# A change to a kernel

A Trainium2 kernel in Tile for eight cores. Each change is traced through the code before it is run; then its result is given, and at the end why.

## The reference

~~~python
import numpy as np
import jax
import jax.numpy as jnp
def _softmax(x, axis=-1):
    return jax.nn.softmax(x, axis=axis)
def _gelu(x):
    return jax.nn.gelu(x, approximate=True)
def _silu(x):
    return jax.nn.silu(x)
def _sigmoid(x):
    return jax.nn.sigmoid(x)
def _layernorm(x, axis=-1, eps=1e-05):
    m = jnp.mean(x, axis=axis, keepdims=True)
    v = jnp.var(x, axis=axis, keepdims=True)
    return (x - m) / jnp.sqrt(v + eps)
def _scatter_add(tgt, idx, src, axis=0):
    return tgt.at[idx].add(src)
def _segment_sum(src, seg, n):
    return jax.ops.segment_sum(src, seg, n)
kernel_name = 'mk_seq_preln_d1_jaxref_r8_e00280'
def setup_float32(seed: int=0):
    np.random.seed(seed)
    _w = jnp.asarray
    def _L0_attn_setup():
        import jax, jax.numpy as jnp
        import numpy as np
        D_MODEL = 128
        N_HEADS = 16
        D_HEAD = D_MODEL // N_HEADS
        RPE_HIDDEN = 32
        def _rpe_bias(T, w1, b1, w2, b2):
            pos = jnp.arange(T, dtype=jnp.float32)
            rel = pos[:, None] - pos[None, :]
            rel = jnp.sign(rel) * jnp.log1p(jnp.abs(rel))
            h = jax.nn.relu(rel[..., None] * w1[0] + b1)
            bias = h @ w2 + b2
            return jnp.transpose(bias, (2, 0, 1))
        key = jax.random.key(0)
        ks = jax.random.split(key, 8)
        B, T = (2, 256)
        s = lambda fan_in: 1.0 / np.sqrt(fan_in)
        return {'x': jax.random.normal(ks[0], (B, T, D_MODEL), dtype=jnp.float32), 'w_qkv': jax.random.uniform(ks[1], (D_MODEL, 3 * D_MODEL), jnp.float32, -s(D_MODEL), s(D_MODEL)), 'b_qkv': jnp.zeros((3 * D_MODEL,), jnp.float32), 'w_out': jax.random.uniform(ks[2], (D_MODEL, D_MODEL), jnp.float32, -s(D_MODEL), s(D_MODEL)), 'b_out': jnp.zeros((D_MODEL,), jnp.float32), 'w1_rpe': jax.random.uniform(ks[3], (1, RPE_HIDDEN), jnp.float32, -1.0, 1.0), 'b1_rpe': jax.random.uniform(ks[4], (RPE_HIDDEN,), jnp.float32, -1.0, 1.0), 'w2_rpe': jax.random.uniform(ks[5], (RPE_HIDDEN, N_HEADS), jnp.float32, -s(RPE_HIDDEN), s(RPE_HIDDEN)), 'b2_rpe': jnp.zeros((N_HEADS,), jnp.float32)}
    _L0_attn_in = _L0_attn_setup()
    def _L0_ffn_setup():
        import jax, jax.numpy as jnp
        import numpy as np
        TOP_K = 2
        key = jax.random.key(0)
        k0, k1, k2, k3, k4 = jax.random.split(key, 5)
        B, S, D, H, E = (4, 256, 128, 256, 8)
        x = jax.random.normal(k0, (B, S, D), dtype=jnp.float32)
        router_w = jax.random.normal(k1, (E, D), dtype=jnp.float32) * D ** (-0.5)
        w_gate = jax.random.normal(k2, (E, D, H), dtype=jnp.float32) * D ** (-0.5)
        w_up = jax.random.normal(k3, (E, D, H), dtype=jnp.float32) * D ** (-0.5)
        w_down = jax.random.normal(k4, (E, H, D), dtype=jnp.float32) * H ** (-0.5)
        return {'x': x, 'router_w': router_w, 'w_gate': w_gate, 'w_up': w_up, 'w_down': w_down}
    _L0_ffn_in = _L0_ffn_setup()
    _d = {'L0_attn_x': _L0_attn_in['x'], 'L0_attn_w_qkv': _L0_attn_in['w_qkv'], 'L0_attn_b_qkv': _L0_attn_in['b_qkv'], 'L0_attn_w_out': _L0_attn_in['w_out'], 'L0_attn_b_out': _L0_attn_in['b_out'], 'L0_attn_w1_rpe': _L0_attn_in['w1_rpe'], 'L0_attn_b1_rpe': _L0_attn_in['b1_rpe'], 'L0_attn_w2_rpe': _L0_attn_in['w2_rpe'], 'L0_attn_b2_rpe': _L0_attn_in['b2_rpe'], 'L0_ffn_router_w': _L0_ffn_in['router_w'], 'L0_ffn_w_gate': _L0_ffn_in['w_gate'], 'L0_ffn_w_up': _L0_ffn_in['w_up'], 'L0_ffn_w_down': _L0_ffn_in['w_down']}
    _x0 = _d['L0_attn_x']
    _d['L0_attn_x'] = jax.random.normal(jax.random.fold_in(jax.random.key(0), 1), (4, 1024, 128), dtype=_x0.dtype)
    del _x0
    return _d
def reference_float32(L0_attn_x, L0_attn_w_qkv, L0_attn_b_qkv, L0_attn_w_out, L0_attn_b_out, L0_attn_w1_rpe, L0_attn_b1_rpe, L0_attn_w2_rpe, L0_attn_b2_rpe, L0_ffn_router_w, L0_ffn_w_gate, L0_ffn_w_up, L0_ffn_w_down):
    def _L0_attn_ref(x, w_qkv, b_qkv, w_out, b_out, w1_rpe, b1_rpe, w2_rpe, b2_rpe):
        import jax, jax.numpy as jnp
        import numpy as np
        D_MODEL = 128
        N_HEADS = 16
        D_HEAD = D_MODEL // N_HEADS
        RPE_HIDDEN = 32
        def _rpe_bias(T, w1, b1, w2, b2):
            pos = jnp.arange(T, dtype=jnp.float32)
            rel = pos[:, None] - pos[None, :]
            rel = jnp.sign(rel) * jnp.log1p(jnp.abs(rel))
            h = jax.nn.relu(rel[..., None] * w1[0] + b1)
            bias = h @ w2 + b2
            return jnp.transpose(bias, (2, 0, 1))
        B, T, C = x.shape
        qkv = x @ w_qkv + b_qkv
        q, k, v = jnp.split(qkv, 3, axis=-1)
        def heads(t):
            return jnp.transpose(t.reshape(B, T, N_HEADS, D_HEAD), (0, 2, 1, 3))
        q, k, v = (heads(q), heads(k), heads(v))
        scores = jnp.einsum('bhtd,bhsd->bhts', q, k) / np.sqrt(D_HEAD)
        scores = scores + _rpe_bias(T, w1_rpe, b1_rpe, w2_rpe, b2_rpe)[None]
        attn = jax.nn.softmax(scores, axis=-1)
        out = jnp.einsum('bhts,bhsd->bhtd', attn, v)
        out = jnp.transpose(out, (0, 2, 1, 3)).reshape(B, T, C)
        return out @ w_out + b_out
    def _L0_ffn_ref(x, router_w, w_gate, w_up, w_down):
        import jax, jax.numpy as jnp
        import numpy as np
        TOP_K = 2
        B, S, D = x.shape
        E = router_w.shape[0]
        xt = x.reshape(-1, D)
        logits = xt @ router_w.T
        topk_vals, topk_idx = jax.lax.top_k(logits, TOP_K)
        g = jax.nn.sigmoid(topk_vals)
        g = g / (g.sum(axis=-1, keepdims=True) + 1e-10)
        out = jnp.zeros_like(xt)
        for e in range(E):
            ge = jnp.sum(jnp.where(topk_idx == e, g, jnp.zeros_like(g)), axis=-1)
            h = jax.nn.silu(xt @ w_gate[e]) * (xt @ w_up[e])
            out = out + ge[:, None] * (h @ w_down[e])
        return out.reshape(B, S, D)
    x = L0_attn_x
    x = x + _L0_attn_ref(_layernorm(x, axis=-1), L0_attn_w_qkv, L0_attn_b_qkv, L0_attn_w_out, L0_attn_b_out, L0_attn_w1_rpe, L0_attn_b1_rpe, L0_attn_w2_rpe, L0_attn_b2_rpe)
    x = x + _L0_ffn_ref(_layernorm(x, axis=-1), L0_ffn_router_w, L0_ffn_w_gate, L0_ffn_w_up, L0_ffn_w_down)
    return x
_drawn_inputs = setup_float32
def setup_float32(seed=0):
    import zlib
    import numpy as np
    out = dict(_drawn_inputs(seed))
    spreads = {'L0_attn_b_qkv': (0.0, 0.1), 'L0_attn_b_out': (0.0, 0.1), 'L0_attn_b2_rpe': (0.0, 0.8)}
    factors = {'L0_attn_b1_rpe': 5.084}
    for name, (base, spread) in spreads.items():
        noise = np.random.default_rng([zlib.crc32(name.encode()), seed]).standard_normal(out[name].shape)
        drawn = base * np.exp(spread * noise) if base else spread * noise
        out[name] = jnp.asarray(drawn.astype(out[name].dtype))
    for name, factor in factors.items():
        out[name] = (out[name] * factor).astype(out[name].dtype)
    return out
def setup_inputs():
    return {k: jnp.asarray(v).astype(jnp.bfloat16) for k, v in setup_float32(0).items()}
def reference(**inputs):
    out = reference_float32(**{k: v.astype(jnp.float32) for k, v in inputs.items()})
    return jax.tree.map(lambda v: v.astype(jnp.bfloat16), out)
~~~

## The kernel

This version passes the check below. Parts that the changes do not touch are left out, as marked.

~~~python
import contextlib
import numpy as np
import concourse.bass as bass
from concourse import mybir
F32 = mybir.dt.float32
BF16 = mybir.dt.bfloat16
U32 = mybir.dt.uint32
ACT = mybir.ActivationFunctionType
ALU = mybir.AluOpType
ET = mybir.EngineType
H = 16
COPY01 = (5, 6, 7)
ON_POOL01 = ()
ON_POOL23 = ()
KEPT = 4
LMAX = float(np.log1p(1023.0))
POOL_UNITS = (16, 26, 29, 33, 35, 48, 50, 52, 54, 56)
POOL_AV = (19, 29, 33, 36, 38, 52, 54, 56, 58, 60)
TR = 896
NW = 640
def input_shard_spec():
    return {}
def _bf16(a):
    import ml_dtypes
    return np.asarray(a, np.float32).astype(ml_dtypes.bfloat16)
def _consts(nc):
    def grp(off):
        r = np.concatenate([np.arange(NW) + off, np.arange(NW) + 512 + off]).astype(np.float32)
        rel = (np.sign(r) * np.log1p(np.abs(r))).astype(np.float32)
        return np.repeat(rel.reshape(2, 1, NW), 32, axis=1).reshape(64, NW)
# ... lines 31 to 36 left out
    pack = np.concatenate(
        [np.eye(128, dtype=np.float32), hm, np.tile(np.arange(8, dtype=np.float32), (128, 1))], axis=1
# ... lines 39 to 47 left out
def _rep(ap, n):
    return bass.AP(ap.tensor, ap.offset, [[0, n]] + [list(d) for d in ap.ap])
def kernel(tc, ins, outs):
# ... lines 51 to 55 left out
    fr_d = nc.dram_tensor("fr", [16, 2048], F32)
    eg_d = [nc.dram_tensor("eg0", [32, NW], BF16), nc.dram_tensor("eg1", [32, NW], BF16)]
    with contextlib.ExitStack() as es:
        cst = es.enter_context(tc.tile_pool(name="cst", bufs=1))
        wk = es.enter_context(tc.tile_pool(name="wk", bufs=3))
        pp = es.enter_context(tc.tile_pool(name="pp", bufs=16))
        pq = es.enter_context(tc.tile_pool(name="pq", bufs=4))
        ps = es.enter_context(tc.tile_pool(name="ps", bufs=3, space=bass.MemoryType.PSUM))
        pm = es.enter_context(tc.tile_pool(name="pm", bufs=1, space=bass.MemoryType.PSUM))
        po = es.enter_context(tc.tile_pool(name="po", bufs=1, space=bass.MemoryType.PSUM))
        mano = es.enter_context(contextlib.ExitStack())
        mano.enter_context(tc.manual_schedule(engines={ET.DVE, ET.Pool, ET.SP}))
        def psS(dtype=F32):
            return ps.tile([128, 1024 if dtype == F32 else 2048], dtype, tag="S", name="S")
        def psM(dtype=F32):
            return pm.tile([128, 512 if dtype == F32 else 1024], dtype, tag="M", name="M")
        def ct(shape, dtype, name):
            return cst.tile(shape, dtype, name=name)
# ... lines 74 to 82 left out
        def load_x(row, n0, n1):
            nc.sync.dma_start(
                out=xt[:, n0:n1, :],
                in_=xf[bass.ds(row, 128 * (n1 - n0)), :].rearrange("(n p) c -> p n c", p=128),
            )
# ... lines 88 to 117 left out
        hm01 = ct([128, H, 128], BF16, "hm01")
        nc.gpsimd.dma_start(out=hcol[:], in_=heads_d[:, :])
        nc.gpsimd.dma_start(out=identbj[:, 0:256], in_=identb_d[:, 0:256])
        nc.gpsimd.dma_start(out=w2c[:], in_=_rep(ins["L0_attn_w2_rpe"][:, :], 4))
        warmp = ct([1, 2], F32, "warmp")
        nc.gpsimd.tensor_tensor(out=warmp[:], in0=warm[:], in1=warm[:], op=ALU.pow)
        nhalf = ct([128, 8], F32, "nhalf")
        nc.vector.memset(nhalf[:], -0.5)
# ... lines 126 to 140 left out
        def rpe_weights():
            for c in range(4):
                s = slice(32 * c, 32 * c + 32)
                nc.vector.tensor_copy(out=w2b[s, c % 2, :], in_=w2c[s, :])
            nc.vector.tensor_copy(out=b2f[:], in_=b2c[:])
            nc.gpsimd.tensor_copy(out=w2h[:], in_=w2b[:])
        hid = ct([128, NW], F32, "hid")
        egs = [ct([32, NW], BF16, "egs0"), ct([32, NW], BF16, "egs1")]
        tab = [ct([128, H, TR], BF16, "tab0"), ct([128, H, TR], BF16, "tab1")]
        def bias_hid(reg, rel):
            s = slice(64 * reg, 64 * reg + 64)
            nc.scalar.activation(out=hid[s, :], in_=rel, func=ACT.Relu, scale=w1f[s, :], bias=b1f[s, :])
        def bias_hid1():
            s = slice(64, 128)
            nc.gpsimd.tensor_scalar(
                out=hid[s, :], in0=relt[s, :], scalar1=w1f[s, :], scalar2=b1f[s, :], op0=ALU.mult, op1=ALU.add
            )
            nc.gpsimd.tensor_scalar(out=hid[s, :], in0=hid[s, :], scalar1=0.0, scalar2=None, op0=ALU.max)
        def bias_mm0(f, a, b):
            for c in range(a, b):
                nc.tensor.matmul(
                    out=f[0:32, 128 * c : 128 * c + 128],
                    lhsT=w2b[0:64].rearrange("p a b -> p (a b)"),
                    rhs=hid[0:64, 128 * c : 128 * c + 128],
                    start=True,
                    stop=True,
                )
        hhi = ct([128, NW], BF16, "hhi")
        hlo = ct([128, NW], BF16, "hlo")
        def bias_split():
            s = slice(64, 128)
            nc.gpsimd.tensor_copy(out=hhi[s, :], in_=hid[s, :])
            nc.gpsimd.tensor_tensor(out=hlo[s, :], in0=hid[s, :], in1=hhi[s, :], op=ALU.subtract)
        def bias_mm_split(a, b):
            s = slice(64, 128)
            f = psM()
            for i, hh in enumerate((hhi, hlo)):
                nc.tensor.matmul(
                    out=f[0:32, 0 : b - a],
                    lhsT=w2h[s].rearrange("p a b -> p (a b)"),
                    rhs=hh[s, a:b],
                    start=(i == 0),
                    stop=(i == 1),
                )
            return f
        def bias_exp(reg, f, a=0, b=NW):
            nc.scalar.activation(out=egs[reg][:, a:b], in_=f[0:32, 0 : b - a], func=ACT.Exp, bias=b2f[:])
        def bias_out(reg):
            (nc.sync, nc.scalar)[reg].dma_start(out=eg_d[reg][:, :], in_=egs[reg][:])
        def table(reg, c0, c1, h0=0, h1=H):
            g = c0 // 512
            src = eg_d[reg][16 * g + h0 : 16 * g + h1, c0 - 512 * g : c1 - 512 * g]
            src = bass.AP(src.tensor, src.offset, [[1, 128]] + [list(d) for d in src.ap])
            nc.sync.dma_start(out=tab[reg][:, h0:h1, c0:c1], in_=src)
# ... lines 195 to 200 left out
        def ln_st(a, b):
            for n in range(a, b):
                nc.vector.bn_stats(out=st[:, n, :], in_=xt[:, n, :])
        def ln_mv(a, b):
            for n in range(a, b):
                nc.vector.bn_aggr(out=mv[:, n, :], in_=st[:, n, :])
        def ln_bn(a, b):
            ln_st(a, b)
            ln_mv(a, b)
        def ln_rstd(a, b):
            nc.vector.tensor_scalar(
                out=ve[:, a:b], in0=mv[:, a:b, 1], scalar1=1e-5, scalar2=None, op0=ALU.add
            )
            nc.gpsimd.tensor_tensor(out=rstd[:, a:b], in0=ve[:, a:b], in1=nhalf[:, a:b], op=ALU.pow)
        def ln_apply(a, b, eng=None):
            for n in range(a, b):
                (eng or nc.vector).tensor_scalar(
                    out=xn[:, n, :],
                    in0=xt[:, n, :],
                    scalar1=mv[:, n, 0:1],
                    scalar2=rstd[:, n : n + 1],
                    op0=ALU.subtract,
                    op1=ALU.mult,
                )
        def ln_transpose(a, b):
            tp = psM(BF16)
            for n in range(a, b):
                nc.tensor.transpose(out=tp[:, 128 * (n - a) : 128 * (n - a) + 128], in_=xn[:, n, :], identity=identj)
            return tp
        KT = ct([128, 1024], BF16, "KT")
# ... lines 231 to 234 left out
        def mm_k(ps_, a, b):
            nc.tensor.matmul(out=ps_, lhsT=wqkv[:, 128:256], rhs=xnT[:, 128 * a : 128 * b], start=True, stop=True)
        def mm_q(ps_, a, b):
            nc.tensor.matmul(out=ps_, lhsT=wqkv[:, 0:128], rhs=xnT[:, 128 * a : 128 * b], start=True, stop=True)
        def mm_v(ps_, a, b):
            for n in range(a, b):
                nc.tensor.matmul(
                    out=ps_[:, 128 * (n - a) : 128 * (n - a) + 128],
                    lhsT=xnT[:, 128 * n : 128 * n + 128],
                    rhs=wqkv[:, 256:384],
                    start=True,
                    stop=True,
                )
# ... lines 248 to 264 left out
        def ev_v(ps_, a, b):
            nc.vector.tensor_copy(
                out=vaug[:, a:b, :, 0:8].rearrange("p n h d -> p (n h) d"),
                in_=ps_.rearrange("p (m d) -> p m d", d=8),
            )
        def heads_mask(o):
            h = slice(8 * o, 8 * o + 8)
            src = hcol[:, h].rearrange("p (h c) -> p h c", c=1).to_broadcast([128, 8, 128])
            nc.scalar.copy(out=hm01[:, h, :], in_=src)
        def q_mask(o, qt, eng=None):
            h = slice(8 * o, 8 * o + 8)
            q = qT[:, 128 * qt : 128 * qt + 128].rearrange("p (o c) -> p o c", o=1)
            (eng or nc.vector).tensor_tensor(
                out=qexp[:, h, qt, :], in0=q.to_broadcast([128, 8, 128]), in1=hm01[:, h, :], op=ALU.mult
            )
# ... lines 280 to 282 left out
        def kb_of(kp_, k):
            return (3, 7)[kp_ // 2] - 2 * (kp_ % 2) - k
        def unit_qk(qt, kp_, k, o):
            S = psS()
            kb = kb_of(kp_, k)
            for i in range(2):
                nc.tensor.matmul(
                    out=S[:, 512 * i : 512 * i + 512],
                    lhsT=KT[:, 128 * kb : 128 * kb + 128],
                    rhs=qexp[:, 8 * o + 4 * i : 8 * o + 4 * i + 4, qt, :],
                    start=True,
                    stop=True,
                )
            return S
        def unit_exp(qt, kp_, k, o, S):
            P = pp.tile([128, 8, 128], BF16, tag="P", name="P")
            nc.scalar.activation(out=P[:], in_=S[:], func=ACT.Exp, scale=float(1.0 / np.sqrt(8.0)))
            pend_mul.append(((qt, kp_, k, o), P))
        def do_mul(pool=False):
            key, P = pend_mul.pop(-1 if pool else 0)
            qt, kp_, k, o = key
            c0 = 128 * (qt + 2 * (kp_ % 2) + k)
            (nc.gpsimd if pool else nc.vector).tensor_tensor(
                out=P[:], in0=P[:], in1=tab[kp_ // 2][:, 8 * o : 8 * o + 8, c0 : c0 + 128], op=ALU.mult
            )
            (pend_pool if pool else pend_av).append((key, P))
        av_count = {}
        def do_av(pend=None):
            (qt, kp_, k, o), P2 = (pend or pend_av).pop(0)
            if qt not in O_tiles:
                O_tiles[qt] = po.tile([128, H, 9], F32, tag="O", name="O")
                av_count[qt] = 0
            O = O_tiles[qt]
            for hh in range(8):
                h = 8 * o + hh
                nc.tensor.matmul(
                    out=O[:, h, :],
                    lhsT=P2[:, hh, :],
                    rhs=vaug[:, kb_of(kp_, k), h, :],
                    start=(av_count[qt] == 0 and hh == 0),
                    stop=(av_count[qt] >= 14),
                    skip_group_check=True,
                )
            av_count[qt] += 1
            if av_count[qt] == 16:
                norm(O_tiles.pop(qt), onp[:, qt, :].rearrange("p (h d) -> p h d", h=H))
                if qt % 2:
                    gens.append(head(qt - 1, onp[:, qt - 1 : qt + 1, :], xtb[:, qt - 1 : qt + 1, :], qt == 3))
                    if qt == 1:
                        head01.append(gens[-1])
        onp = ct([128, 4, 128], BF16, "onp")
        x2s = ct([128, 4, 128], F32, "x2s")
        x2h = ct([128, 4, 2, 128], BF16, "x2h")
        xTb = ct([128, 4, 128], BF16, "xTb")
        xg = ct([128, 8, 4, 128], BF16, "xg")
        def norm(O, on):
            rec = wk.tile([128, H], F32, name="rec")
            nc.vector.reciprocal(out=rec[:], in_=O[:, :, 8])
            nc.vector.tensor_tensor(
                out=on,
                in0=O[:, :, 0:8],
                in1=rec[:].rearrange("p (h o) -> p h o", o=1).to_broadcast([128, H, 8]),
                op=ALU.mult,
            )
        def head(q, on, xres, last):
            cp = nc.scalar.copy if last else nc.vector.tensor_copy
            two = lambda ap: ap.rearrange("p (n c) -> p n c", n=2)
            t1 = psM(BF16)
            for j in range(2):
                nc.tensor.transpose(out=t1[:, 128 * j : 128 * j + 128], in_=on[:, j, :], identity=identb)
            yield
            onT = wk.tile([128, 256], BF16, name="onT")
            cp(out=onT[:], in_=t1[:, 0:256])
            yp = psM()
            for j in range(2):
                o_ = yp[:, 128 * j : 128 * j + 128]
                nc.tensor.matmul(out=o_, lhsT=onT[:, 128 * j : 128 * j + 128], rhs=wout[:], start=True, stop=True)
            yield
            x2 = x2s[:, q : q + 2, :]
            nc.vector.tensor_tensor(out=x2, in0=two(yp[:, 0:256]), in1=xres, op=ALU.add)
            st2 = wk.tile([128, 2, 6], F32, name="st2")
            mv2 = wk.tile([128, 2, 2], F32, name="mv2")
            for j in range(2):
                nc.vector.bn_stats(out=st2[:, j, :], in_=x2s[:, q + j, :])
                nc.vector.bn_aggr(out=mv2[:, j, :], in_=st2[:, j, :])
            rs2 = wk.tile([128, 2], F32, name="rs2")
            ve2 = wk.tile([128, 2], F32, name="ve2")
            nc.vector.tensor_scalar(out=ve2[:], in0=mv2[:, :, 1], scalar1=1e-5, scalar2=None, op0=ALU.add)
            nc.gpsimd.tensor_tensor(out=rs2[:], in0=ve2[:], in1=nhalf[:, 0:2], op=ALU.pow)
            yield
            xn2 = wk.tile([128, 2, 128], F32, name="xn2")
            t2 = psM()
            for j in range(2):
                nc.vector.tensor_scalar(
                    out=xn2[:, j, :],
                    in0=x2s[:, q + j, :],
                    scalar1=mv2[:, j, 0:1],
                    scalar2=rs2[:, j : j + 1],
                    op0=ALU.subtract,
                    op1=ALU.mult,
                )
                nc.tensor.transpose(out=t2[:, 128 * j : 128 * j + 128], in_=xn2[:, j, :], identity=identf)
            yield
            xTf = wk.tile([128, 256], F32, name="xTf")
            cp(out=xTf[:], in_=t2[:, 0:256])
            if last:
                nc.vector.tensor_copy(out=xTb[:, q : q + 2, :], in_=two(t2[:, 0:256]))
            else:
                nc.gpsimd.tensor_copy(out=xTb[:, q : q + 2, :], in_=two(xTf[:]))
            lp = t2[:, 256:512] if last else psM()
            for j in range(2):
                nc.tensor.matmul(
                    out=lp[:, 8 * j : 8 * j + 8],
                    lhsT=pairs(xTf[:], j) if last else xTf[:, 128 * j : 128 * j + 128],
                    rhs=rwf[:],
                    start=True,
                    stop=True,
                )
            yield
            lg = lp
            if not last:
                lg = wk.tile([128, 16], F32, name="lg")
                nc.vector.tensor_copy(out=lg[:], in_=lp[:, 0:16])
            mx = wk.tile([128, 2, 8], F32, name="mx")
            ix = wk.tile([128, 2, 8], U32, name="ix")
            for j in range(2):
                nc.vector.max(out=mx[:, j, :], in_=lg[:, 8 * j : 8 * j + 8])
            for j in range(2):
                nc.vector.max_index(out=ix[:, j, :], in_max=mx[:, j, :], in_values=lg[:, 8 * j : 8 * j + 8])
            ex = wk.tile([128, 2, 2], F32, name="ex")
            nc.gpsimd.tensor_tensor(out=ex[:], in0=inve[:], in1=mx[:, :, 0:2], op=ALU.pow)
            ixf = wk.tile([128, 2, 2], F32, name="ixf")
            nc.vector.tensor_copy(out=ixf[:], in_=ix[:, :, 0:2])
            e0 = wk.tile([128, 2, 2, 8], F32, name="e0")
            nc.vector.tensor_tensor(
                out=e0[:].rearrange("p n k e -> p (n k) e"),
                in0=iota8.rearrange("p (o e) -> p o e", o=1).to_broadcast([128, 4, 8]),
                in1=ixf[:].rearrange("p n (k o) -> p (n k) o", o=1).to_broadcast([128, 4, 8]),
                op=ALU.is_equal,
            )
            yield 0
            sg = wk.tile([128, 2, 2], F32, name="sg")
            sm = wk.tile([128, 2, 1], F32, name="sm")
            nc.vector.tensor_scalar(out=sg[:], in0=ex[:], scalar1=1.0, scalar2=None, op0=ALU.add)
            nc.vector.reciprocal(out=sg[:], in_=sg[:])
            nc.vector.scalar_tensor_tensor(
                out=sm[:], in0=sg[:, :, 0:1], scalar=1e-10, in1=sg[:, :, 1:2], op0=ALU.add, op1=ALU.add
            )
            nc.vector.reciprocal(out=sm[:], in_=sm[:])
            nc.vector.tensor_tensor(out=sg[:], in0=sg[:], in1=sm[:].to_broadcast([128, 2, 2]), op=ALU.mult)
            nc.vector.tensor_tensor(
                out=e0[:].rearrange("p n k e -> p (n k) e"),
                in0=e0[:].rearrange("p n k e -> p (n k) e"),
                in1=sg[:].rearrange("p n (k o) -> p (n k) o", o=1).to_broadcast([128, 4, 8]),
                op=ALU.mult,
            )
            ge = wk.tile([128, 2, 8], F32 if last else BF16, name="ge32" if last else "ge")
            nc.vector.tensor_tensor(out=ge[:], in0=e0[:, :, 0, :], in1=e0[:, :, 1, :], op=ALU.add)
            if last:
                gsb.append(ge)
                yield 1
            def gates(gb, half_, j):
                for i in range(4):
                    nc.tensor.matmul(
                        out=gb[:, 128 * i : 128 * i + 128],
                        lhsT=ge[:, j, 4 * half_ + i : 4 * half_ + i + 1].to_broadcast([128, 128]),
                        rhs=identb,
                        start=True,
                        stop=True,
                    )
            def gated(gb, half_, j, via=False):
                if via:
                    gs = wk.tile([128, 512], BF16, name="gsb")
                    nc.scalar.copy(out=gs[:], in_=gb[:, 0:512])
                    gb = gs
                nc.vector.tensor_tensor(
                    out=xg[:, 4 * half_ : 4 * half_ + 4, q + j, :],
                    in0=gb[:, 0:512].rearrange("p (e t) -> p e t", e=4),
                    in1=xTb[:, q + j : q + j + 1, :].to_broadcast([128, 4, 128]),
                    op=ALU.mult,
                )
            def residual():
                nc.gpsimd.tensor_copy(out=x2h[:, q : q + 2, 0, :], in_=x2s[:, q : q + 2, :])
                nc.gpsimd.tensor_tensor(
                    out=x2h[:, q : q + 2, 1, :],
                    in0=x2s[:, q : q + 2, :],
                    in1=x2h[:, q : q + 2, 0, :],
                    op=ALU.subtract,
                )
            if last:
                residual()
                return
            for half_ in range(2):
                for j in range(2):
                    gb = psM()
                    gates(gb, half_, j)
                    yield
                    gated(gb, half_, j)
            residual()
        def pairs(ap, b):
            return ap.rearrange("p (m b) -> p b m", b=2)[:, b, :]
        u01 = ct([128, KEPT, 512], BF16, "u01")
        def up(out, q, e):
            for k in range(2):
                nc.tensor.matmul(
                    out=out[:, 256 * k : 256 * k + 256],
                    lhsT=wu[:, e, 128 * k : 128 * k + 128],
                    rhs=xg[:, e, q : q + 2, :].rearrange("p n t -> p (n t)"),
                    start=True,
                    stop=True,
                )
        def ups(q=0):
            for e in range(KEPT):
                ub = psM()
                up(ub, q, e)
                yield
                nc.vector.tensor_copy(out=u01[:, e, :], in_=ub[:])
        def silus(q, i):
            g = psS()
            for jj in range(4):
                nc.tensor.matmul(
                    out=g[:, 256 * jj : 256 * jj + 256],
                    lhsT=wg[:, 2 * i + jj // 2, 128 * (jj % 2) : 128 * (jj % 2) + 128],
                    rhs=xTb[:, q : q + 2, :].rearrange("p n t -> p (n t)"),
                    start=True,
                    stop=True,
                )
            th = pp.tile([128, 2, 512], BF16, tag="P", name="th")
            nc.scalar.activation(out=th[:].rearrange("p a b -> p (a b)"), in_=g[:], func=ACT.Silu)
            return th
        def tail23(Y, gsb, copies):
            cnt = [0]
            def acc(lhsT, rhs, out_, last):
                nc.tensor.matmul(
                    out=out_, lhsT=lhsT, rhs=rhs, start=(cnt[0] == 0), stop=last, skip_group_check=True
                )
                cnt[0] += 1
            def residual_in():
                for j in range(2):
                    for hl in range(2):
                        w = identbj[:, (384, 256)[j] : (384, 256)[j] + 256]
                        for b in range(2):
                            acc(pairs(w, b), x2h[:, 2 + j, hl, :], Y[:, 128 * b : 128 * b + 128], False)
            pend = []
            def weigh():
                i, y_ = pend.pop(0)
                for c in range(2):
                    zs = pq.tile([128, 2, 128], BF16, tag="gsb%d" % c, name="zs")
                    e = 2 * i + c
                    eng = "aaaaaaav"[e]
                    yc = y_[:, 256 * c : 256 * c + 256].rearrange("p (b t) -> p b t", b=2)
                    if eng == "a":
                        for b in range(2):
                            nc.scalar.activation(
                                out=zs[:, b, :], in_=yc[:, b, :], func=ACT.Copy, scale=ge[:, b, e : e + 1]
                            )
                    else:
                        (nc.vector if eng == "v" else nc.gpsimd).tensor_tensor(
                            out=zs[:],
                            in0=yc,
                            in1=ge[:, :, e : e + 1].to_broadcast([128, 2, 128]),
                            op=ALU.mult,
                        )
                    acc(identb, zs[:].rearrange("p b t -> p (b t)"), Y[:, 0:256], e == 7)
            gth = {}
            gub = {}
            def g(i):
                gth[i] = silus(2, i)
            def u(i):
                gub[i] = psS()
                for c in range(2):
                    for k in range(2):
                        nc.tensor.matmul(
                            out=gub[i][:, 512 * c + 256 * k : 512 * c + 256 * k + 256],
                            lhsT=wu[:, 2 * i + c, 128 * k : 128 * k + 128],
                            rhs=xTb[:, 2:4, :].rearrange("p n t -> p (n t)"),
                            start=True,
                            stop=True,
                        )
            def m(i, yt):
                th, ub = gth[i], gub[i]
                for c in range(2):
                    uv = ub[:, 512 * c : 512 * c + 512]
                    e = 2 * i + c
                    if e in copies:
                        uc = pq.tile([128, 512], BF16, tag="uc", name="uc")
                        nc.scalar.copy(out=uc[:], in_=uv)
                        uv = uc[:]
                    eng = nc.gpsimd if e in ON_POOL23 else nc.vector
                    eng.tensor_tensor(out=th[:, c, :], in0=th[:, c, :], in1=uv, op=ALU.mult)
                    for b in range(2):
                        for k in range(2):
                            nc.tensor.matmul(
                                out=yt[:, 256 * c + 128 * b : 256 * c + 128 * b + 128],
                                lhsT=pairs(th[:, c, 256 * k : 256 * k + 256], b),
                                rhs=wd[:, e, k, :],
                                start=(k == 0),
                                stop=(k == 1),
                            )
                pend.append((i, yt))
            g(0)
            g(1)
            yield
            g(2)
            yield
            u(0)
            g(3)
            yield
            u(1)
            ge = gsb[0]
            m(0, psM()[:])
            yield
            u(2)
            residual_in()
            m(1, psS()[:, 0:512])
            u(3)
            weigh()
            m(2, psM()[:])
            weigh()
            m(3, psS()[:, 0:512])
            weigh()
            weigh()
            nc.scalar.copy(out=y23[:, 0:128], in_=Y[:, 0:128])
            nc.vector.tensor_copy(out=y23[:, 128:256], in_=Y[:, 128:256])
        def ffn(q, Y, yout, ths):
            cnt = [0]
            def acc(lhs, rhs, last):
                for b in range(2):
                    nc.tensor.matmul(
                        out=Y[:, 128 * b : 128 * b + 128],
                        lhsT=pairs(lhs, b),
                        rhs=rhs,
                        start=(cnt[0] == 0),
                        stop=last,
                        skip_group_check=True,
                    )
                    cnt[0] += 1
            for j in range(2):
                for hl in range(2):
                    acc(identbj[:, (384, 256)[j] : (384, 256)[j] + 256], x2h[:, q + j, hl, :], False)
            ubs = {}
            slot = [None]
            def ahead(n):
                for e in range(KEPT, 8):
                    if e in ubs or len(ubs) >= n:
                        continue
                    i = len(ubs)
                    if i % 2 == 0:
                        slot[0] = psS()
                    ubs[e] = slot[0][:, 512 * (i % 2) : 512 * (i % 2) + 512]
                    up(ubs[e], q, e)
            hTs = []
            for e in range(8):
                if e % 2 == 0:
                    hp = pp.tile([128, 2, 512], BF16, tag="P", name="hT")
                hT = hp[:, e % 2, :]
                if e == 0:
                    ahead(8)
                    for c in COPY01:
                        uc = pq.tile([128, 512], BF16, tag="uc", name="uc")
                        nc.scalar.copy(out=uc[:], in_=ubs[c])
                        ubs[c] = uc[:]
                u = ubs[e] if e in ubs else u01[:, e, :]
                eng = nc.gpsimd if e in ON_POOL01 else nc.vector
                eng.tensor_tensor(out=hT, in0=ths[e // 2][:, e % 2, :], in1=u, op=ALU.mult)
                hTs.append(hT)
                yield
                for i in ([e - 1] if e else []) + ([7] if e == 7 else []):
                    for k in range(2):
                        acc(hTs[i][:, 256 * k : 256 * k + 256], wd[:, i, k, :], i == 7 and k == 1)
            yield
            nc.scalar.copy(out=yout, in_=Y[:, 0:256])
        flag = ct([1, 1], U32, "flag")
        safe = ct([128, 4], F32, "safe")
        def guard():
            G = psM()
            for i in range(2):
                nc.gpsimd.tensor_copy(out=gmask[:, 16 * i : 16 * i + 16], in_=hmask)
            for i in range(2):
                w = wqkv[:, 128 * i : 128 * i + 128]
                nc.tensor.matmul(out=G[:, 128 * i : 128 * i + 128], lhsT=w, rhs=w, start=True, stop=True)
            hx = wk.tile([32, 2], F32, name="hx")
            aw2 = wk.tile([32, 16], F32, name="aw2")
            b2a = wk.tile([16, 1], F32, name="b2a")
            one = wk.tile([128, 1], F32, name="one")
            ba = wk.tile([128, 1], F32, name="ba")
            g_ = nc.gpsimd
            g_.memset(safe[:], 1.0)
            g_.memset(one[:], 1.0)
            def absv(out, in_):
                nc.vector.scalar_tensor_tensor(out=out, in0=in_, scalar=-1.0, in1=in_, op0=ALU.mult, op1=ALU.max)
            absv(hx[:, 0:1], w1f[0:32])
            absv(aw2[:], w2b[0:32, 0, :])
            absv(b2a[:], b2f[0:16])
            absv(ba[:], bf[:])
            g_.tensor_scalar(out=hx[:, 0:1], in0=hx[:, 0:1], scalar1=LMAX, scalar2=b1f[0:32], op0=ALU.mult, op1=ALU.add)
            g_.tensor_scalar(out=hx[:, 0:1], in0=hx[:, 0:1], scalar1=0.0, scalar2=None, op0=ALU.max)
            g_.tensor_scalar(out=safe[:, 3:4], in0=ba[:], scalar1=0.5, scalar2=None, op0=ALU.is_le)
            yield
            ga = wk.tile([128, 2, 128], F32, name="ga")
# ... lines 683 to 689 left out
            gs = wk.tile([128, 2], F32, name="gs")
# ... lines 691 to 694 left out
            F = psM()
# ... lines 696 to 700 left out
            C = psM()
            nc.tensor.matmul(out=C[0:1, 0:4], lhsT=one[:], rhs=safe[:], start=True, stop=True)
            yield
            low = wk.tile([1, 4], F32, name="low")
# ... lines 705 to 707 left out
        def shifted():
            space = [(t[:].rearrange("p h c -> p (h c)")) for t in tab]
            used = [0, 0]
            def ct(shape, dtype, name):
                n = int(np.prod(shape[1:])) * (2 if dtype == F32 else 1)
                i = 0 if used[0] + n <= H * TR else 1
                ap = space[i][0 : shape[0], used[i] : used[i] + n]
                used[i] += n
                ap = ap.bitcast(F32) if dtype == F32 else ap
                return ap if len(shape) == 2 else ap.rearrange("p (a b) -> p a b", a=shape[1])
            relr = ct([32, 2048], F32, "relr")
            fr = ct([16, 2048], F32, "fr_s")
            nc.sync.dma_start(out=relr[:], in_=_rep(rels_d[0, :], 32))
            nc.scalar.activation(out=relr[:], in_=relr[:], func=ACT.Relu, scale=w1f[0:32, :], bias=b1f[0:32, :])
            for i in range(4):
                f = psM()
                c = slice(512 * i, 512 * i + 512)
                nc.tensor.matmul(out=f[0:16, :], lhsT=w2b[0:32, 0, :], rhs=relr[:, c], start=True, stop=True)
# ... lines 726 to 736 left out
            mx = wk.tile([128, 8], F32, name="mxs")
            nmx = wk.tile([128, 1], F32, name="nmx")
            rc = wk.tile([128, 1], F32, name="rc")
# ... lines 740 to 744 left out
            with tc.For_i(0, 4, 1) as b:
# ... lines 746 to 748 left out
                for n in range(8):
                    nc.vector.tensor_scalar(
# ... lines 751 to 753 left out
                        scalar2=rstd[:, n : n + 1],
                        op0=ALU.subtract,
                        op1=ALU.mult,
                    )
                    tp = psM()
                    nc.tensor.transpose(out=tp[:, 0:128], in_=xnf[:], identity=identf)
                    nc.vector.tensor_copy(out=xr[:, 128 * (7 - n) : 128 * (8 - n)], in_=tp[:, 0:128][:, ::-1])
                for i in range(2):
                    qk = psS()
                    for c in range(2):
                        nc.tensor.matmul(
# ... lines 765 to 770 left out
                    if i == 0:
                        nc.scalar.activation(out=qf[:], in_=qk[:][:, ::-1], func=ACT.Identity, bias=bf[:])
                    else:
                        nc.scalar.copy(out=kr[:], in_=qk[:])
                for n in range(8):
                    vp = psM()
                    nc.tensor.matmul(
                        out=vp[:, 0:128], lhsT=xr[:, 128 * n : 128 * n + 128], rhs=wf[:, 256:384], start=True, stop=True
                    )
                    ev_v(vp[:, 0:128], n, n + 1)
                for h in range(H):
                    src = fr_d[h : h + 1, :]
                    nc.sync.dma_start(out=tabh[:], in_=bass.AP(src.tensor, src.offset, [[1, 128], [1, 1920]]))
                    with tc.For_i(0, 8, 1) as qt:
# ... lines 785 to 791 left out
                        S = psS()
# ... lines 793 to 800 left out
                        nc.scalar.activation(out=pb[:], in_=sb[:], func=ACT.Exp, bias=nmx[:])
                        tp = psM(BF16)
                        for n in range(8):
                            c_ = slice(128 * n, 128 * n + 128)
                            nc.tensor.transpose(out=tp[:, c_], in_=pb[:, c_], identity=identb)
                        nc.vector.tensor_copy(out=pT[:], in_=tp[:])
                        O = po.tile([128, 16], F32, tag="O", name="Os")
# ... lines 808 to 823 left out
                with tc.For_i(0, 2, 1) as g:
# ... lines 825 to 833 left out
                    for q, y in ((0, y01), (2, y23)):
                        Y = po.tile([128, 256], F32, tag="O", name="Y")
# ... lines 836 to 843 left out
        with tc.manual_schedule(engines={ET.PE, ET.Activation}):
            f0 = psS()
            for _ in range(10):
                nc.tensor.matmul(
# ... lines 848 to 863 left out
            nc.vector.tensor_copy(out=xnT[:, 0:256], in_=tpa[:, 0:256])
            nc.gpsimd.tensor_copy(out=bf[:], in_=bqk[:, 0:1])
            ln_bn(2, 4)
            ln_rstd(2, 4)
            qa = psM()
            kv = po.tile([128, 512], F32, tag="O", name="kv")
            mm_q(qa[:, 0:128], 0, 1)
# ... lines 871 to 893 left out
        def with_bias(out, in_):
            for n in range(4):
                nc.gpsimd.tensor_tensor(out=out[:, n, :], in0=in_[:, n, :], in1=browb[:], op=ALU.add)
        rwf = ct([128, 8], F32, "rwf")
        def prologue_rest():
# ... lines 899 to 911 left out
            bias_split()
            kb_ = psM()
            mm_k(kb_[:, 0:256], 2, 4)
            nc.vector.tensor_copy(out=KT[:, 256:512], in_=kb_[:, 0:256])
# ... lines 916 to 921 left out
            nc.vector.tensor_copy(out=xnT[:, 512:1024], in_=tpc[:, 0:512])
            kc = psM()
            mm_k(kc[:], 4, 8)
            for c in (256, 0):
                nc.vector.tensor_copy(out=KT[:, 512 + c : 768 + c], in_=kc[:, c : c + 256])
            yield
            vb = psM()
            mm_v(vb[:, 0:256], 2, 4)
            ev_v(vb[:, 0:256], 2, 4)
# ... lines 931 to 935 left out
            yield
            vc = psM()
            mm_v(vc[:], 4, 8)
            ev_v(vc[:], 4, 8)
# ... lines 940 to 951 left out
            yield
            qb = psM()
            mm_q(qb[:, 0:384], 1, 4)
            ev_q(qb[:, 0:384], 1, 4)
            q_mask(0, 1, nc.gpsimd)
            q_mask(1, 1, nc.gpsimd)
            yield
            yield
            br = psM()
            nc.tensor.matmul(out=br[0:1, 0:128], lhsT=bqk[:, 2:3], rhs=wout[:], start=True, stop=False)
            nc.tensor.matmul(out=br[0:1, 0:128], lhsT=ones1[:, 0:1], rhs=bout[:], start=False, stop=True)
            nc.vector.tensor_copy(out=brow[:], in_=br[0:1, 0:128])
            nc.vector.tensor_copy(out=brow2[:, 0, :], in_=brow[:])
            nc.vector.tensor_tensor(out=brow2[:, 1, :], in0=brow[:], in1=brow2[:, 0, :], op=ALU.subtract)
            yield
            br = psM()
            for j in range(2):
                nc.tensor.matmul(out=br[:, 0:128], lhsT=ones1[:], rhs=brow2[:, j, :], start=(j == 0), stop=(j == 1))
            nc.vector.tensor_copy(out=browb[:], in_=br[:, 0:128])
            with_bias(xtb, xt[:, 0:4, :])
            nc.vector.tensor_copy(out=rwf[:], in_=rwb[:])
            yield
            yield from guard()
            q_mask(0, 2, nc.gpsimd)
            yield
            yield
            q_mask(1, 2, nc.vector)
            yield
            yield
            q_mask(0, 3, nc.gpsimd)
            yield
            yield
            q_mask(1, 3, nc.vector)
            yield
            yield
        y01 = ct([128, 256], BF16, "y01")
        y23 = ct([128, 256], BF16, "y23")
        def step():
            for g_ in list(gens):
                if next(g_, 1) == 1:
                    gens.remove(g_)
                    if g_ is head01[0]:
                        gens.append(ups())
        N = len(u_order)
        pro = prologue_rest()
        S_q = {m: unit_qk(*u_order[m]) for m in range(2)}
        acto = contextlib.ExitStack()
        for n in range(N):
            if n == 16:
                acto.enter_context(tc.manual_schedule(engines={ET.Activation}))
            next(pro, None)
            unit_exp(*u_order[n], S_q.pop(n))
            for m in (n + 1, n + 2):
                if m < N and m not in S_q and (m == n + 1 or n >= 0):
                    S_q[m] = unit_qk(*u_order[m])
            if n in POOL_UNITS:
                do_mul(True)
            if pend_pool and n in POOL_AV:
                do_av(pend_pool)
            if n >= 4:
                for i in range(2):
                    if len(pend_mul) > 1:
                        do_mul()
                        if len(pend_av) > 1:
                            do_av()
            step()
        while pend_mul:
            do_mul()
        while pend_av:
            do_av()
        acto.close()
        mano.close()
        last = gens.pop()
        e01 = ct([128, 8, 256], BF16, "e01")
        e23 = ct([128, 8, 256], BF16, "e23")
        op = out.rearrange("b t c -> (b t c)").rearrange("(r t c) -> t r c", r=8, c=256)
        tail = contextlib.ExitStack()
        tail.enter_context(tc.manual_schedule(engines={ET.DVE, ET.Activation}))
        Y4 = po.tile([128, 512], F32, tag="O", name="Y4")
        Y = Y4[:, 0:256]
        ths = []
        f01 = ffn(0, Y, y01[:], ths)
        f23 = tail23(Y4[:, 256:512], gsb, ())
        next(last, None)
        ths.append(silus(0, 0))
        next(last, None)
        ths.append(silus(0, 1))
        ths.append(silus(0, 2))
        ths.append(silus(0, 3))
        next(f01, None)
        next(f01, None)
        next(last, None)
        next(f01, None)
        next(f01, None)
        tail.enter_context(tc.manual_schedule(engines={ET.PE}))
        next(last, None)
        next(f01, None)
        next(last, None)
        next(f23, None)
        next(f01, None)
        next(f23, None)
        next(last, None)
        next(f01, None)
        next(f23, None)
        next(f01, None)
        next(last, None)
        next(f01, None)
        next(f23, None)
        next(f01, None)
        with tc.collective(replica_groups=[list(range(8))], shared_outs=[e01[:], e23[:]], sems=2) as cc:
            pat = "R p f -> S p R f"
            inc = cc.remote_dma_broadcast_einops(e01[:], y01[:], remote_sem=cc.sems[0], repeat=pat)
            next(last, None)
            next(f23, None)
            tail.close()
            cc.wait_inc(cc.sems[0], inc, acquire=[e01[:]])
            nc.sync.dma_start(out=op[0:128], in_=e01[:])
            cc.remote_dma_broadcast_einops(e23[:], y23[:], remote_sem=cc.sems[1], repeat=pat)
            cc.wait_inc(cc.sems[1], inc, acquire=[e23[:]])
        nc.sync.dma_start(out=op[128:256], in_=e23[:])
        fv = nc.values_load(flag[0:1, 0:1], min_val=0, max_val=1)
        with tc.If(fv > 0):
            shifted()
~~~

## The check

Each version is built for the chip and then run in the instruction-level simulator with its race detector on. The run must end, and the outputs must be finite and agree with the reference within bounds. A version can fail by a data race, a semaphore race, a deadlock, NaN or inf, wrong values, a read of memory that it has not written, or a refusal by the build. The simulator fills memory that was never written with NaN and refuses most reads of bytes that still belong to an earlier tile. Tile gives a tile its slot at its first write; tiles of one tag take their slots in the order in which the code first writes them, while other ready work may be reordered; a deadlock over slots is found when the kernel is built.

## Change 1, to the kernel above

~~~diff
--- before.py
+++ after.py
@@ -365,6 +365,16 @@
             for j in range(2):
                 nc.vector.bn_stats(out=st2[:, j, :], in_=x2s[:, q + j, :])
                 nc.vector.bn_aggr(out=mv2[:, j, :], in_=st2[:, j, :])
+            def residual():
+                nc.gpsimd.tensor_copy(out=x2h[:, q : q + 2, 0, :], in_=x2s[:, q : q + 2, :])
+                nc.gpsimd.tensor_tensor(
+                    out=x2h[:, q : q + 2, 1, :],
+                    in0=x2s[:, q : q + 2, :],
+                    in1=x2h[:, q : q + 2, 0, :],
+                    op=ALU.subtract,
+                )
+            if last:
+                residual()
             rs2 = wk.tile([128, 2], F32, name="rs2")
             ve2 = wk.tile([128, 2], F32, name="ve2")
             nc.vector.tensor_scalar(out=ve2[:], in0=mv2[:, :, 1], scalar1=1e-5, scalar2=None, op0=ALU.add)
@@ -389,7 +399,7 @@
                 nc.vector.tensor_copy(out=xTb[:, q : q + 2, :], in_=two(t2[:, 0:256]))
             else:
                 nc.gpsimd.tensor_copy(out=xTb[:, q : q + 2, :], in_=two(xTf[:]))
-            lp = t2[:, 256:512] if last else psM()
+            lp = (psS if last else psM)()
             for j in range(2):
                 nc.tensor.matmul(
                     out=lp[:, 8 * j : 8 * j + 8],
@@ -461,16 +471,7 @@
                     in1=xTb[:, q + j : q + j + 1, :].to_broadcast([128, 4, 128]),
                     op=ALU.mult,
                 )
-            def residual():
-                nc.gpsimd.tensor_copy(out=x2h[:, q : q + 2, 0, :], in_=x2s[:, q : q + 2, :])
-                nc.gpsimd.tensor_tensor(
-                    out=x2h[:, q : q + 2, 1, :],
-                    in0=x2s[:, q : q + 2, :],
-                    in1=x2h[:, q : q + 2, 0, :],
-                    op=ALU.subtract,
-                )
             if last:
-                residual()
                 return
             for half_ in range(2):
                 for j in range(2):
@@ -580,6 +581,8 @@
                                 stop=(k == 1),
                             )
                 pend.append((i, yt))
+            residual_in()
+            yield
             g(0)
             g(1)
             yield
@@ -593,7 +596,6 @@
             m(0, psM()[:])
             yield
             u(2)
-            residual_in()
             m(1, psS()[:, 0:512])
             u(3)
             weigh()
@@ -1045,6 +1047,7 @@
         next(f01, None)
         tail.enter_context(tc.manual_schedule(engines={ET.PE}))
         next(last, None)
+        next(f23, None)
         next(f01, None)
         next(last, None)
         next(f23, None)
~~~

### Trace

1. The diff, hunk by hunk.
 - `head`: `residual()` is defined in the third stage and called there if `last`. It writes `x2h[:, 2:4]` from `x2s[:, 2:4]` on Pool.
 - `lp`, if `last`: a fresh tile of tag "S" (two banks, three slots) replaces `t2[:, 256:512]`.
 - The old definition and call of `residual` go.
 - `tail23`: `residual_in(); yield` is put before `g(0)`, and the call after `u(2)` goes. It touches `Y4[:, 256:512]`.
 - The tail driver: one extra `next(f23, None)` follows the fourth `next(last, None)`.

2. Is `x2h` written before the moved read? The driver calls `last` three times before `tail.enter_context(... {ET.PE})`. The third call traces `out=x2` and now `residual()`. The first `f23` call follows the fourth `last` call, so `x2h[:, 2 + j, hl, :]` has its writer under the same name. The Pool operands are SBUF only, hence legal. In the non-last head the closure is still called at the end, with the same `q`. This closes by order of code and data dependence.

3. Do the later `f23` stages keep their places? The new sequence is last#4, f23#1 (residual), f01#5, last#5, f23#2 (`g(0)`, `g(1)`), f01#6, f23#3 (`g(2)`), last#6, f01#7, f23#4, f01#8, last#7, f01#9, f23#5 (`m(0)`), f01#10, then last#8 and f23#6 in the collective. `xTb[:, 2:4]` is traced in last#5, before `g(0)`. `gsb.append(ge)` is in last#7, before `ge = gsb[0]` in f23#5. Six calls meet five yields plus the end, so `y23` is still written.

4. Can `lp` in tag "S" deadlock? The writes of S in order are four silus, two `ahead` tiles, `lp`, then `g(0)`, `g(1)`, `g(2)`. With three slots, `lp` follows the fourth silu. `g(0)` and `g(1)` follow the two `ahead` tiles: of experts 4 and 5, 5 is copied and 4 is read by the DVE in f01#5. Of experts 6 and 7, both are copied. `g(2)` can need the slot of `lp`, whose last reader is `max_index` in last#6, written after `g(2)`. Before it DVE has the product of e=5, with inputs `ths[2]` and a copied `uc`, neither of which needs `g(2)`. `lp`'s matmuls come earlier on PE. PE waits on DVE, DVE waits on nothing later on PE: no cycle.

5. Does `lp` have legal readers? `max` and `max_index` take `lg[:, 8 * j : 8 * j + 8]`, one PSUM input each on VectorE, with `mx` in SBUF. Each output is eight fp32 columns in one bank. Legal.

6. What does the moved `residual_in` do to the bank? `Y4` is `[128, 512]` F32: 2048 bytes, exactly one bank. `ffn` owns columns 0:256 and `tail23` columns 256:512. Both use `start=(cnt[0] == 0)` with separate counters, so each group has one start. The Trainium skill's PSUM page states that a first-flag matmul clears the bits over the whole 2 KiB bank in the quadrants it writes; a later matmul without the flag overwrites where the bit is clear. Both groups write all 128 partitions.

7. `f01` by hand. Call 1: eight residual matmuls, the first with start, `ahead(8)`, product e=0. Call 2: product e=1, no accumulation. Call 3: expert 0 accumulated. Call 4: expert 1 accumulated. Calls 5 to 9 accumulate experts 2 to 7; call 10 copies `Y` to `y01`.

8. Before the change, `residual_in` ran in the fifth `f23` call, after f01#10 had finished the group, so clearing hurt nothing. Now its start matmul is issued between f01#4 and f01#5. It clears the bits of columns 0:256 while keeping the data. Expert 2's k=0 matmuls then overwrite both halves b=0 and b=1: the residual and experts 0 and 1 vanish from `y01`.

9. Could another order of PE save it? PE was not under manual order during the first four f01 calls. If the `f23` start came after f01's start, f01 loses what it has summed. If it came before, f01's start clears columns 256:512 and `tail23` loses what it has summed. In each order the group that started first has at least its first matmul in the bank and later adds more, so something is lost. `skip_group_check=True` leaves the overlap unchecked.

10. Weighing: slots, stage order and new operands close. The two overlapping groups in one bank are certain. The lost residual is of the order of the output itself, finite and far outside bounds; the PSUM page says no error is raised. The forecast is wrong values in the rows from `y01`.

Verdict before the run: it gives wrong values (chance of passing: 3 in 100).

### Result

The version gave wrong values.

~~~text
AssertionError: relative error 6.634276e-01 > 2e-2
assert 0.6634275879368035 < 0.02
~~~

## Trying a fix

Step 8 found it: the `start` of `residual_in` strikes `Y4` mid-sum, and relative error 0.663 > 2e-2 fits the lost terms. This repair leaves one clear in this bank. `ffn`'s first matmul supplies it, so `acc` in `tail23` should never start.

~~~diff
--- before.py
+++ after.py
@@ -513,10 +513,8 @@
             return th
         def tail23(Y, gsb, copies):
-            cnt = [0]
             def acc(lhsT, rhs, out_, last):
                 nc.tensor.matmul(
-                    out=out_, lhsT=lhsT, rhs=rhs, start=(cnt[0] == 0), stop=last, skip_group_check=True
-                )
-                cnt[0] += 1
+                    out=out_, lhsT=lhsT, rhs=rhs, start=False, stop=last, skip_group_check=True
+                )
             def residual_in():
                 for j in range(2):
~~~

The start in f01#1 clears all of `Y4`; the first `residual_in` matmul on each half of columns 256:512 then overwrites, and later ones add. The risk is queue order: that start must precede f23#1. Its operands `x2h[:, 0:2]` are ready early, while `x2h[:, 2:4]` needs the last head's transposes, sum and Pool work, and f23#1 is traced later. Slots and stages already ran to the comparison, so a pass is likely. Chance of passing: 90 in 100.

The patched version passed the check.

The run bears out the cause and the patch, which cures the fault: only `ffn` clears the bank now. The whole of change 1 is kept. The price is that `tail23` relies on the start in the first `f01` call reaching PE's queue first. The pass shows the order of this build; the patched version was not run on a chip.

## Why change 1 failed

The PSUM page of the Trainium skill gives the deciding rule: a start matmul clears the written bits of the whole bank in the quadrants it writes, not the data, and a later matmul without start overwrites where the bit is clear. Before the change `residual_in()` stood after `u(2)`, when `f01` had issued its last accumulation, so its start cleared only bits that nobody needed. `skip_group_check=True` guards nothing. By that page's measurements a trn2 chip loses the sums too, without an error.

The trace in hindsight. The forecast was right, and by the real cause; steps 6 to 8 decided it. Recounted: four residual calls of `acc` in `ffn` give eight matmuls, expert 1 is accumulated in call 4, and six `f23` calls meet five yields and the end. Step 9 left open which group started first, and the message does not tell; in the patched build the start of `f01` came first, or the residual in columns 256:512 would have been lost. Step 4's closing of the slot question is supported by the patched version, which keeps `lp = (psS if last else psM)()`, the earlier `residual()` and the extra `next(f23, None)`.

To carry over. When a change moves the first matmul of an accumulation group, list every other group that writes the same 2 KiB bank in the same 32-partition quadrants. Check that none has begun and still has matmuls to add after that start, and that none of their starts falls inside the moved group, even where the columns are disjoint. If groups on disjoint columns must overlap there, one remedy is to let only the first matmul issued in that bank and those quadrants carry the start.
